# A change to a kernel

A Trainium2 kernel in raw Bass. Each change is traced through the code before it is run; then its result is given, and at the end why.

## The inputs

The reference program's inputs, by name, type and shape:

~~~text
x: float32 [8, 512, 256]
cond_256: float32 [8, 64]
cond_64: float32 [8, 64]
mask_SxS_bk1: bool [512, 512]
L0_cond_Wq: float32 [256, 256]
L0_cond_Wk: float32 [256, 256]
L0_cond_Wv: float32 [256, 256]
L0_cond_Wo: float32 [256, 256]
L0_cond_rms_scale: float32 [256]
L0_cond_Wc: float32 [512, 64]
L0_cond_bc: float32 [512]
L1_cond_rms_w: float32 [256]
L1_cond_wg_W: float32 [256, 8]
L1_cond_wg_b: float32 [8]
L1_cond_gg_W: float32 [64, 8]
L1_cond_gg_b: float32 [8]
L1_cond_W1: float32 [8, 256, 512]
L1_cond_b1: float32 [8, 512]
L1_cond_W2: float32 [8, 512, 512]
L1_cond_b2: float32 [8, 512]
L1_cond_W3: float32 [8, 512, 256]
L1_cond_b3: float32 [8, 256]
L2_cond_input_basis: float32 [64, 256]
L2_cond_mode_to_rank: float32 [64, 64]
L2_cond_output_basis: float32 [64, 256]
L3_cond_q_right: float32 [4, 64]
L3_cond_spectral_gate: float32 [1, 1, 1, 64]
~~~

## The kernel

This version passes the check below. Parts that the changes do not touch are left out, as marked.

~~~python
import numpy as np
from contextlib import ExitStack
import concourse.bass as bass
import concourse.mybir as mybir
F32 = mybir.dt.float32
F32R = mybir.dt.float32r
BF16 = mybir.dt.bfloat16
U8 = mybir.dt.uint8
I32 = mybir.dt.int32
U32 = mybir.dt.uint32
ALU = mybir.AluOpType
ACT = mybir.ActivationFunctionType
AX = mybir.AxisListType
P = 128
B, S, E = 8, 512, 256
H = 16
D = E // H
C = 64
NX = 8
M = 512
KT = E // P
ST = S // P
NT = B * ST
GH = 4
NG = H // GH
GROUPS = B * NG
PARTS = 3
FIRST_SENDS = ((0, 2, 4), (1, 3), (5,)), ((1,), (), (4,))
FIRST_KEY_SENDS = ((0, 0),), ((5, 0), (2, 1), (3, 1))
FIRST_PROJECTS = range(3, 7)
PAIRS = [(0, 0), (1, 0), (0, 1), (1, 1), (0, 2), (2, 0)]
KQ = len(PAIRS) * D
STACK_STEPS = 3
MASKED = -7.0 * 2.0 ** 125
SEEDED_HEADS = (3,), (0,), (3,), (0,)
SHIFTS = 2
FLOOR = -1.0e38
TW = 256
TT = TW // P
TOPK = 2
NTILES = B * S * TOPK // TW + NX - 1
REGION = B * S + TW
NULL_ROW = NX * REGION
LOST_ROW = NULL_ROW + TW
RW = E + 2
KB = 64
BETA = 3
HT = M // P
CW = 512
NS, NL, NY, ROWS_FIRST = 7, 4, 3, 5
QD = E // 4
W_COLS = ((0, KT * M), (KT * M, (KT + HT) * M), ((KT + HT) * M, (KT + HT) * M + HT * E))
W_ALL = W_COLS[2][1]
B_ALL = 2 * HT + E
CHUNKS = NX * W_ALL // CW
CHUNK_BUFFERS = 3
WARM = 12
MATRIX_PAUSE = 0
KNOWN = B - 2
EARLY = (KNOWN * S * TOPK - NX * (TW - 1)) // TW
LATE = NTILES - EARLY
assert EARLY % 2 == 0
HALVES = EARLY // 2, (LATE + 1) // 2
TABLE_PARTS = 5
class Signal:
    def __init__(self, sem, events, step=1):
        self.sem, self.value, n = sem, {}, 0
        for event in events:
            n += step
            self.value[event] = n
    def at(self, event):
        return self.sem, self.value[event]
class Count:
    def __init__(self, sem, stages):
        self.sem, self.value, self.n, total = sem, {}, 0, 0
        for stage, steps in stages:
            total += steps
            self.value[stage] = total
    def at(self, stage, before=0):
        return self.sem, self.value[stage] - before
class Queue:
    def __init__(self, engine):
        self.engine, self.seen = engine, {}
    def wait_ge(self, sem, value):
        if value > self.seen.get(sem.name, 0):
            self.seen[sem.name] = value
            self.engine.wait_ge(sem, value)
def chain(b, out):
    apart = 2 if b == B - 1 else 1
    if b == 0:
        out.append(("shift_rows", b))
    for st in range(ST):
# ... lines 93 to 95 left out
    for _ in range({KNOWN - 1: 11, KNOWN: 16, B - 1: 6}.get(b, 8)):
        yield
    for st in range(ST):
# ... lines 99 to 101 left out
    for _ in range({KNOWN - 1: 3, B - 1: 10}.get(b, 5)):
        yield
    out.append(("keep", b))
    for k in range(KT):
        yield
        out.append(("turn_x1", b, k))
    for st in range(ST):
        out.append(("square_x1", b, st))
        yield
    out.append(("root_x1", b))
    for _ in range(4):
        yield
    out.append(("gate", b))
    yield
    out.append(("logits", b))
    for _ in range(7 if b == B - 1 else 2):
        yield
    for step in ("gate_max", "gate_exp", "gate_norm"):
        out.append((step, b))
        for _ in range(1 if step == "gate_exp" else apart):
# ... lines 122 to 124 left out
        for _ in range(apart):
# ... lines 126 to 132 left out
        out.append(("shift_rows", b + 1))
    for _ in range(4 if b == KNOWN - 1 else 6):
        yield
    out.append(("place", b))
    yield
    out.append(("ranks", b))
    if b == B - 1:
# ... lines 140 to 142 left out
    for _ in range(2):
# ... lines 144 to 154 left out
        for st in range(ST):
# ... lines 156 to 200 left out
def attention_order(out):
    def project_steps(b):
        return [("project", b, qk, half) for qk in range(2) for half in range(2)]
    def value_steps(b):
        steps = [("project_v", b, st) for st in range(ST)]
        for n in reversed(range(STACK_STEPS if b else 0)):
            steps.insert(n + 1, ("stack", b, n))
        return steps
    def finish_steps(b):
        return [("project_o", b, st) for st in range(ST)] + [("chain", b)]
    chains, todo, rests, parted = [], [], [], []
    def work_off():
        step = todo.pop(0)
        if step[0] == "chain":
            chains.append(chain(step[1], out))
        else:
            out.append(step)
            if step[0] == "project":
                rests.append(("rest",) + step[1:])
        if todo and todo[0][0] == "stack":
            work_off()
    for half in range(2):
        for qk in range(2):
# ... lines 224 to 231 left out
        for qk, part in ((0, 0), (0, 1), (1, 0), (0, 2), (1, 2)):
            out.append(("send", qk, half, part))
    out.append(("constants",))
    out.extend(value_steps(0))
    for i in range(GROUPS + 3):
        b = i // NG
        if i % NG == 0 and b + 1 < B:
            todo[:0] = project_steps(b + 1)
# ... lines 240 to 243 left out
        for k in range(ST):
            if i % NG == 2 and k == 2 and 0 <= b - 1 < B - 1:
                todo += finish_steps(b - 1)
            g, kt = (i - 2, k - 2) if k > 1 else (i - 3, ST - 2 + k)
            for n in range(GH):
                if i < GROUPS:
                    out.append(("row", i, n, k))
                if k == 0 and n == 0 and 0 <= i - 1 < GROUPS:
                    out.append(("split_maxima", i - 1))
                if 0 <= i - 2 < GROUPS:
                    out.append(("col", i - 2, k, n))
                    if i == 2 and k % 2 == 0 and n == 2:
                        out.append(("clear", i - 2, k, 0))
                if (i, k, n) == (GROUPS + 2, 0, 2):
                    for m in range(HT):
                        out.append(("layer1", 0, m))
                if n == 2 and k % 2 == 0 and 0 <= g < GROUPS:
                    out.append(("weigh", g, kt))
                    out.append(("weigh", g, kt + 1))
                if i * ST + k in FIRST_PROJECTS and n == 1 and i < 2:
# ... lines 264 to 276 left out
                        out.append(("turn_back", i - 3))
                if (i < GROUPS or i < GROUPS + 2 and n % 2) and chains and next(chains[0], chains) is chains:
                    chains.pop(0)
            if k == 1 and 0 <= i - 1 < GROUPS:
                out.append(("maxima_rows", i - 1))
            n, step = divmod((i - 1) * ST + k, 2)
            for name, c in ((("store_chunk", n - 2), ("split_chunk", n - 1), ("fetch_chunk", n)), ())[step]:
                if 0 <= c < CHUNKS:
# ... lines 285 to 297 left out
                out.append(("stacks",))
                for layer in range(3):
                    out.append(("fetch_weights", layer, 1))
            for _ in range(2 if len(todo) > 12 else 1):
                if todo and i >= 2:
                    work_off()
    out.extend(todo)
    return chains
def expert_order(out, side, later):
    def fetch(layer, j):
        if j < NTILES:
            out.append(("fetch_weights", layer, j))
    def fetch_rows(j):
        if j < NTILES:
            out.extend((("fetch_rows", j), ("fetch_biases", j)))
    def add_output(j, tt):
        if j >= 0:
            out.append(("add", j, tt))
    def small_step(matrix):
        if next(later, out) is out and matrix:
            next(side, out)
    out.extend((("experts", "transfers"), ("fetch_biases", 2)))
    for j in range(3, ROWS_FIRST):
        fetch_rows(j)
    out.append(("quaternions",))
    fetch(0, 2)
    for j in range(NTILES):
        for m in range(HT):
            out.append(("layer2", j, m))
            small_step(m % 2 == 0)
            if (j, m) == (0, 1):
                out.extend((("experts", "engines"), ("turn", 1)))
        fetch(1, j + 2)
        add_output(j - 1, TT - 1)
        for m in range(HT):
            if j + 1 < NTILES:
                out.append(("layer1", j + 1, m))
            small_step(m == 1)
        fetch(0, j + 3)
        for tt in range(TT):
            out.append(("layer3", j, tt))
            small_step(tt == 0)
        fetch(2, j + 2)
        if j:
            fetch_rows(j - 1 + ROWS_FIRST)
        for tt in range(TT - 1):
            add_output(j, tt)
        if j + 2 < NTILES:
            out.append(("turn", j + 2))
    add_output(NTILES - 1, TT - 1)
    assert next(side, out) is out and next(later, out) is out
    for pair in range(1, B // 2 + 1):
        for step in ("ranked", "mixed"):
            if pair < B // 2:
                out.append((step, pair))
        if pair > 1:
            out.extend((("combined", 2 * pair - 2), ("combined", 2 * pair - 1)))
# ... lines 355 to 362 left out
        for st in range(ST):
# ... lines 364 to 367 left out
def stages(order, name):
    return [tuple(at) for step, *at in order if step == name]
def build(nc, d, out):
    with ExitStack() as ctx:
        _build(nc, ctx, d, out)
def _build(nc, ctx, d, out):
    V, A, G, T = nc.vector, nc.scalar, nc.gpsimd, nc.tensor
    first, second, third = [], [], []
# ... lines 376 to 378 left out
        def __init__(self):
            self.order = first
        def append(self, step):
            self.order.append(step)
        def extend(self, steps):
            self.order.extend(steps)
    writer = Writer()
    def piece_by_piece():
        for _ in range(MATRIX_PAUSE):
            yield
        for _ in pieces:
            writer.extend(side)
            side.clear()
            yield
        writer.extend(side)
        side.clear()
    def later(chains):
        for rest in chains:
            yield from rest
        for st in range(ST):
            writer.append(("project_o", B - 1, st))
            yield
        yield from chain(B - 1, writer)
    chains = attention_order(writer)
    writer.order = second
    expert_order(writer, piece_by_piece(), later(chains))
    final_order(third)
    order = first + second + third
    phase = ExitStack()
    def sb(name, shape, dt=F32):
        return phase.enter_context(nc.sbuf_tensor(name, shape, dt))
    def lasting(name, shape, dt=F32):
        return ctx.enter_context(nc.sbuf_tensor(name, shape, dt))
    bank = [ctx.enter_context(nc.psum_tensor(f"bank{i}", [P, 512], F32)) for i in range(8)]
# ... lines 413 to 421 left out
    with nc.sbuf_tensor("stacks0", [P, 2, H, S], BF16) as stacks0:
        pass
    w0 = lasting("w0", [P, W_ALL // CW, 2, CW], F32R)
    with ExitStack() as before:
        x2T = [before.enter_context(nc.sbuf_tensor(f"x2T{i}", [P, KT, S], F32)) for i in range(2)]
        fin = [before.enter_context(nc.sbuf_tensor(f"fin{i}", [P, ST, E], F32)) for i in range(2)]
        x2b = [before.enter_context(nc.sbuf_tensor(f"x2b{i}", [P, ST, E], F32)) for i in range(NL)]
# ... lines 429 to 452 left out
    logits = lasting("logits", [P, ST + 1, NX])
    ranks = lasting("ranks", [P, 2 * ST, NX])
# ... lines 455 to 465 left out
    parts = [sb(f"parts{i}", [P, 2, PARTS, S], BF16) for i in range(2)]
    rest = [sb(f"rest{i}", [P, S]) for i in range(2)]
    identb = sb("identb", [P, P], BF16)
    mneg = sb("mneg", [P, 2, ST, S], BF16)
    qst = [stacks0[:, 0], sb("qst1", [P, H, S], BF16)]
    kst = [stacks0[:, 1], sb("kst1", [P, H, S], BF16)]
    vaug = [sb(f"vaug{i}", [P, ST, H, D + 1]) for i in range(2)]
    junk = [sb(f"junk{i}", [P, S], BF16) for i in range(2)]
    rowmax = [sb(f"rowmax{i}", [P, GH, ST]) for i in range(2)]
    m2 = [sb(f"m2_{i}", [P, ST, P], BF16) for i in range(2)]
    mrow = [sb(f"mrow{i}", [GH * SHIFTS, S], BF16) for i in range(2)]
# ... lines 477 to 487 left out
    def tile_buffers(i):
        return ([sb(f"rowsT{i}_{n}", [P, KT, TW], F32R) for n in range(2)], [sb(f"hid1_{i}_{n}", [P, HT, TW], F32R) for n in range(2)],
                [sb(f"hid2_{i}_{n}", [P, HT, TW], F32R) for n in range(2)])
    biases, rows = [sb("biases0", [P, B_ALL])], [sb(f"rows{i}", [P, TT, RW]) for i in range(2)]
# ... lines 492 to 509 left out
    split_dram = nc.dram_tensor("split_parts", (B, 2, PARTS, H // 8 * P, S), BF16, kind="Internal").ap()
    modulation_dram = nc.dram_tensor("modulations", (B, 2 * E), F32, kind="Internal").ap()
    x2_dram = nc.dram_tensor("x2", (B * S + TW, E), F32, kind="Internal").ap()
    split_weights = nc.dram_tensor("split_weights", (NX, P, W_ALL // CW, 2, CW), U32, kind="Internal").ap()
    routed = nc.dram_tensor("routed", (LOST_ROW + P, RW), F32, kind="Internal").ap()
    def sem(name):
        return ctx.enter_context(nc.semaphore(name))
    def signal(name, events, step=1):
        return Signal(sem(name), events, step)
    def of(name):
        return stages(order, name)
    projects, rows_at, cols_at = of("project"), of("row"), of("col")
# ... lines 522 to 525 left out
    row_scored = signal("row_scored", rows_at)
# ... lines 527 to 559 left out
    max_found = signal("max_found", rows_at)
# ... lines 561 to 564 left out
    PICKS = {"gate_max": 1, "gate_norm": 2, "pick": 2, "picked": 2, "index": 1}
# ... lines 566 to 568 left out
    TABLE = 4, 7, 3, 4, 6
    tables = Count(sem("tables"), [(s, TABLE[s[2]] + ((0, 0, 0, 0, 5), (1, 1, 0, 0, 0))[s[1]][s[2]]) for s in order if s[0] == "table"])
    MATRIX = {"gram": 2, "eliminate": 3, "norm": 3, "unit": 1,
              "gate_quat": 1, "right": 4, "left": 2, "spread": 4, "basis_copy": 1, "basis_quat": 5, "basis_done": 1,
              "ranked": 1, "combined": 1}
    ROOT = (1,) + (4,) * BETA
    ORTHOGONAL = (2,) + ROOT[1:] + (3, 3)
    def matrix_steps(s):
        if s[0] in ("orthogonalise", "root"):
            return ORTHOGONAL[s[1]] if s[0] == "orthogonalise" else ROOT[s[2]]
        return MATRIX[s[0]] - (s[0] == "left" and s[2] == 0)
# ... lines 580 to 588 left out
    constants_made = sem("constants_made")
    lows = signal("lows", projects)
    max_split = Count(sem("max_split"), [(at, SHIFTS) for at in of("split_maxima")])
    CHOICE = {"logits": 2, "gate_max": 1, "gate_norm": 1, "pick": 3, "picked": 2, "count": 1, "ranks": 7, "slot": 1, "index": 3,
# ... lines 593 to 596 left out
    ROOTED = {"shift_rows": ST, "residual": 2 + 4 * BETA, "normalised": ST, "root_x1": 2 + 4 * BETA}
# ... lines 598 to 618 left out
    dma_quat = sem("dma_quat")
    dma_x2 = [sem(f"dma_x2_{i}") for i in range(NL)]
    dma_out = [sem(f"dma_out{i}") for i in range(2)]
    CONSTANTS = 23
    MASKS = 4
    CHANGED = 2 * NTILES
    N_ENDS = NX
    N_SMALL, N_COND, N_WO, N_QUAT = 9, 4, 2 * GH, 7
    PREPARED = 1 + KT + 3
    misc_stages = ("project", "project_v", "modulation", "maxima_rows", "project_o", "turn_x1", "gate", "place", "gram",
                   "eliminate", "turn", "mixed", "combined", "turn_x2")
    misc_users = [s for s in order if s[0] in misc_stages and s[:2] != ("project_v", 0)]
    misc_place = {s: n for n, s in enumerate(misc_users)}
    col_place = {at: n for n, at in enumerate(cols_at)}
    row_place = {at: n for n, at in enumerate(rows_at)}
    seeded = signal("seeded", [(gi, kt, hh) for gi, kt, hh in cols_at if gi and hh in SEEDED_HEADS[kt]])
# ... lines 635 to 637 left out
    outs_place = {at: n for n, at in enumerate(of("layer3"))}
    def evicted(step):
        name, *at = step
        at = tuple(at)
        if name in ("gram", "eliminate", "combined"):
            return matrix.at(step, 1 if name == "gram" else 0)
        return {"project": rests, "project_v": v_ready, "modulation": gains, "maxima_rows": max_rows, "project_o": o_ready,
                "turn_x1": x1T_ready, "gate": logits_ready, "place": ranks_ready, "mixed": mixed_ready, "turn": rows_split,
                "turn_x2": x2T_whole, "last": summed}[name].at(at)
    def misc_bank(step):
        n = misc_place[step]
        return bank[6 + n % 2], n >= 2 and evicted(misc_users[n - 2])
    def value_bank(b, st):
        if b == 0:
            return bank[3 + st // 2][:, st % 2 * E:(st % 2 + 1) * E], False
        ps, freed = misc_bank(("project_v", b, st))
        return ps[:, 0:E], freed
    def hidden_bank(step):
        n = hidden_place[step]
        if n < 4:
            return bank[n], False
        name, *at = hidden_users[n - 4]
        freed = summed.at(tuple(at)) if name == "last" else rectified.at((int(name[-1]), *at))
        return bank[n % 4], freed
    LAST_GROUP = GROUPS - 1
    def chunk_stored(c):
        return dma_split[c % CHUNK_BUFFERS], 16 * (c // CHUNK_BUFFERS + 1)
    def layer_loaded(layer, j):
        return dma_layer[layer][j % 2], 16 * (j // 2 + 1 + (j % 2 == 0))
    def biases_loaded(j):
        return dma_biases[j % NS], 16 * (j // NS + 1)
    def weights_of(j, layer, a, b):
        chunk, first = divmod(W_COLS[layer][0] + a, CW)
        return [w[j % 2][:, chunk, n, first:first + b - a] for n in range(2)]
    def last_product(layer, j):
        return multiplied[layer].at((j, (HT, HT, TT)[layer] - 1))
    def stacks_loaded(queue, b, half):
        if b == 0:
            queue.wait_ge(dma_first[half], 2 * 16 * len(PAIRS))
        else:
            for qk in range(2):
                queue.wait_ge(dma_stack[qk], 16 * len(PAIRS) * b)
    def first_rows(qk, half, part, r):
        assert PAIRS[r][qk] == part
        return ((qst, kst)[qk][0][r:KQ:len(PAIRS), half * (H // 2):(half + 1) * (H // 2), :], parts[qk][:, half, part, :])
    def last_col(b):
        return col_scored.at((b * NG + NG - 1, ST - 1, GH - 1))
    def weighed_all(gi):
        return weighed.at((gi, ST - 1))
# ... lines 687 to 689 left out
    def wide(a):
        return a.unsqueeze(2).to_broadcast([P, ST, NX])
    oh, eq = (gt[:, 4], gt[:, 5]), gt[:, 3]
    def serial(queue, count):
        def step(op, *args, **kw):
            if count.n:
                queue.wait_ge(count.sem, count.n)
            op(*args, **kw).then_inc(count.sem, 1)
            count.n += 1
        return step
    def first_guess(step, O, y, v):
        step(O.tensor_scalar, y.bitcast(I32), v.bitcast(I32), -0.5, float(0x5f3759df), ALU.mult, ALU.add)
    def better_guess(step, O, y, v, tmp):
        step(O.tensor_tensor, tmp, y, y, ALU.mult)
        step(O.tensor_tensor, tmp, tmp, v, ALU.mult)
        step(O.tensor_scalar, tmp, tmp, -0.5, 1.5, ALU.mult, ALU.add)
        step(O.tensor_tensor, y, y, tmp, ALU.mult)
    def inverse_rms(step, O, sums):
        step(O.tensor_scalar, sums[:, 1], sums[:, 0], 1.0 / E, 1e-6, ALU.mult, ALU.add)
        first_guess(step, O, sums[:, 3], sums[:, 1])
        for _ in range(BETA):
            better_guess(step, O, sums[:, 3], sums[:, 1], sums[:, 2])
    def projections_over(queue):
        queue.wait_ge(*v_projected.at((B - 1, ST - 1)))
        queue.wait_ge(*lows.at(projects[-1]))
        for qk in range(2):
            queue.wait_ge(dma_parts[qk], 32 * (B - 1))
    def stacks_over(queue):
        queue.wait_ge(*last_col(B - 1))
        queue.wait_ge(*max_found.at((LAST_GROUP, GH - 1, ST - 1)))
        queue.wait_ge(*max_turned.at((LAST_GROUP,)))
    def attention_over(queue):
        queue.wait_ge(*max_found.at((LAST_GROUP, GH - 1, ST - 1)))
        queue.wait_ge(*weighed_all(LAST_GROUP))
        queue.wait_ge(*normal.at((LAST_GROUP,)))
        for c in range(CHUNKS - CHUNK_BUFFERS, CHUNKS):
            queue.wait_ge(*chunk_stored(c))
    def sync_program(engine):
        sp = Queue(engine)
        start = nc.sync.dma_start
        def load_x(b):
            if b >= 2:
                sp.wait_ge(*v_projected.at((b - 2, ST - 1)))
            start(xT[b % 2][:, :, :], xT_dram[:, b * S:(b + 1) * S].rearrange("(k p) s -> p k s", p=P)).then_inc(dma_x[b % 2], 16)
        def load_gain(b):
            if b >= 2:
                sp.wait_ge(*rooted.at(("normalised", b - 2)))
            sp.wait_ge(dma_modulations, 16)
            start(gain_shift[b % 2][:, :], modulation_dram[b:b + 1].to_broadcast([P, 2 * E])).then_inc(dma_gain[b % 2], 16)
        def load_xin(b):
            if b >= 2:
                sp.wait_ge(*rooted.at(("normalised", b - 2)))
            start(xin[b % 2][:, :, :], x_dram[b * S:(b + 1) * S, :].rearrange("(j p) e -> p j e", p=P)).then_inc(dma_xin[b % 2], 16)
# ... lines 743 to 749 left out
        for step in order:
            name, *at = step
            if name == "send":
                qk, half, part = at
                sp.wait_ge(*(high, middle, lows)[part].at((0, qk, half)))
                for r in FIRST_SENDS[qk][part]:
                    start(*first_rows(qk, half, part, r)).then_inc(dma_first[half], 16)
            elif name == "part" and at[0]:
                b, qk, half = at
                sp.wait_ge(*lows.at((b, qk, half)))
                start(split_dram[b, qk][:, half * P:(half + 1) * P, :].rearrange("n p s -> p n s"),
                      parts[qk][:, half]).then_inc(dma_parts[qk], 16)
            elif name == "stack":
                b, n = at
                for qk in range(2):
                    sp.wait_ge(dma_parts[qk], 32 * b)
                    if b >= 2:
                        sp.wait_ge(*last_col(b - 2))
                    for r in range(n, len(PAIRS), STACK_STEPS):
                        start((qst, kst)[qk][b % 2][r:KQ:len(PAIRS), :, :].rearrange("d (a h) s -> d a (h s)", a=2),
                              split_dram[b, qk, PAIRS[r][qk]].rearrange("(a d h) s -> d a (h s)", a=2, d=D)).then_inc(dma_stack[qk], 16)
            elif name == "project_v":
                b, st = at
                if st == ST - 1 and b + 2 < B:
# ... lines 774 to 791 left out
            elif name == "prepare":
                sp.wait_ge(constants_made, CONSTANTS)
                start(routed[NULL_ROW:NULL_ROW + TW, :].rearrange("(t p) c -> p t c", p=P), empty[:, :, :]).then_inc(dma_pad, 16)
                start(x2_dram[B * S:, :].rearrange("(t p) c -> p t c", p=P), empty[:, :, 0:E]).then_inc(dma_pad, 16)
            elif name == "maxima_rows":
                gi, = at
                b = gi // NG
                sp.wait_ge(*max_rows.at((gi,)))
                if b >= 2:
                    sp.wait_ge(*last_col(b - 2))
                start(qst[b % 2][KQ:KQ + SHIFTS, gi % NG * GH:(gi % NG + 1) * GH, :], mrow[gi % 2][:, :]).then_inc(dma_mrow[gi % 2], 16)
            elif name == "pads":
                sp.wait_ge(*gate_pool.at(("ranks", B - 1)))
                for x in range(NX):
                    row = nc.sync.value_load(ends[0:1, x:x + 1], min_val=0, max_val=NULL_ROW - TW)
                    start(routed[bass.ds(row, TW), :].rearrange("(t p) c -> p t c", p=P), empty[:, :, :]).then_inc(dma_ends, 16)
            elif name == "fetch_chunk":
                c, = at
# ... lines 810 to 902 left out
    def tensor_program(engine):
        pe = Queue(engine)
        def take(bank_and_signal):
            ps, freed = bank_and_signal
            if freed:
                pe.wait_ge(*freed)
            return ps
        def products(ps, weights, factors):
            for k, (w, x) in enumerate(zip(weights, factors)):
                for n, (p, q) in enumerate(((0, 0), (0, 1), (1, 0))):
                    product = T.matmul(ps, w[p], x[q], start=(k == 0 and n == 0), stop=(k == len(weights) - 1 and n == 2))
            return product
        def side_stage(step):
            name, *at = step
            if name == "gram":
                ps = take(misc_bank(step))
                pe.wait_ge(dma_small, 16 * N_SMALL)
                T.matmul(ps[0:KB, 0:KB], raw[:, 0], raw[:, 0], start=True, stop=True).then_inc(side_pe.sem, 1)
            elif name == "eliminate":
                j, = at
                ps = take(misc_bank(step))
                pe.wait_ge(ident_made, 2)
                pe.wait_ge(*matrix.at(("eliminate", j - 1) if j else ("gram",)))
                pe.wait_ge(constants_made, CONSTANTS)
                T.matmul(ps[:, 0:2 * KB], ident[:, j:j + 1].to_broadcast([P, P]), elim[:, :],
                         start=True, stop=True).then_inc(side_pe.sem, 1)
            elif name == "mixed":
                pair, = at
                ps = take(misc_bank(step))
                pe.wait_ge(*matrix.at(("ranked", pair)))
                T.matmul(ps[:, 0:E], mtrT[:, :], rcob[pair % 2][:, 0], start=True, stop=True).then_inc(side_pe.sem, 1)
            elif name == "combined":
                b, = at
                ps = take(misc_bank(step))
                pe.wait_ge(*mixed_ready.at((b // 2,)))
                pe.wait_ge(padded, 2)
                pe.wait_ge(dma_quat, 16 * N_QUAT)
                for k in range(KT):
                    product = T.matmul(ps[:, k * E:(k + 1) * E], basis[:, b % 2, k * P:(k + 1) * P], rcob[b // 2 % 2][:, 1],
                                       start=True, stop=True)
                product.then_inc(side_pe.sem, 1)
        pe.wait_ge(ident_made, 2)
        for _ in range(WARM):
            T.matmul(bank[0][:, 0:P], ident[:, :], ident[:, :], start=True, stop=True)
        for step in order:
# ... lines 948 to 957 left out
            elif name == "project_v":
# ... lines 959 to 962 left out
                for k in range(KT):
                    product = T.matmul(ps, xT[b % 2][:, k, st * P:(st + 1) * P], wv[:, k, :],
                                       start=(k == 0), stop=(k == KT - 1))
                product.then_inc(v_projected.sem, 1)
            elif name == "modulation":
                ps = take(misc_bank(step))
                pe.wait_ge(prepared, PREPARED)
                pe.wait_ge(dma_cond, 16 * N_COND)
                pe.wait_ge(constants_made, CONSTANTS)
                T.matmul(ps[0:B, :], condS[:, :], wc, start=True, stop=True).then_inc(modulated.sem, 1)
            elif name == "row":
                gi, hh, st = at
                b, h = gi // NG, gi % NG * GH + hh
                n = row_place[gi, hh, st]
                if n >= 3:
                    pe.wait_ge(*max_found.at(rows_at[n - 3]))
                stacks_loaded(pe, b, h // (H // 2))
                T.matmul(bank[n % 3][:, :], qst[b % 2][0:KQ, h, st * P:(st + 1) * P], kst[b % 2][0:KQ, h, :],
                         start=True, stop=True).then_inc(row_scored.sem, 1)
            elif name == "col":
                gi, kt, hh = at
                b, h = gi // NG, gi % NG * GH + hh
                n = col_place[gi, kt, hh]
                ps = bank[3 + n % 2]
                seed = (gi, kt, hh) in seeded.value
                if seed:
                    pe.wait_ge(*seeded.at((gi, kt, hh)))
                else:
                    pe.wait_ge(*(exped.at(cols_at[n - 2]) if n >= 2 else v_ready.at((0, ST - 1))))
                pe.wait_ge(dma_mrow[gi % 2], 16 * (gi // 2 + 1))
                pe.wait_ge(constants_made, CONSTANTS)
                limit = seed or (gi, kt, hh) in cleared.value
                product = T.matmul(ps[:, :], kst[b % 2][0:KQ + SHIFTS, h, kt * P:(kt + 1) * P], qst[b % 2][0:KQ + SHIFTS, h, :],
                                   start=not seed, stop=limit, skip_group_check=seed)
                if not limit:
                    pe.wait_ge(masks_made, MASKS)
                    product = T.matmul(ps[:, :], identb[:, :], mneg[:, 1, kt, :], start=False, stop=True)
                product.then_inc(col_scored.sem, 1)
            elif name == "weigh":
                gi, kt = at
# ... lines 1003 to 1118 left out
    def scalar_program(engine):
        act = Queue(engine)
        def square(sums, src, n):
            if n >= 2:
                act.wait_ge(squares.sem, n - 1)
            A.activation(squared[n % 2][:, :], src, ACT.Square, accum_out=sums).then_inc(squares.sem, 1)
        for step in order:
# ... lines 1126 to 1161 left out
            elif name == "maxima_rows":
                gi, = at
                ps, _ = misc_bank(step)
                act.wait_ge(*max_turned.at((gi,)))
                if gi >= 2:
                    act.wait_ge(dma_mrow[gi % 2], 16 * (gi // 2))
                A.activation(mrow[gi % 2][:, :], ps[0:GH * SHIFTS, :], ACT.Copy).then_inc(max_rows.sem, 1)
            elif name == "col":
                gi, kt, hh = at
                n = col_place[gi, kt, hh]
                act.wait_ge(*col_scored.at((gi, kt, hh)))
                if n >= len(pt):
                    act.wait_ge(*weighed.at(cols_at[n - len(pt)][:2]))
                A.activation(pt[n % len(pt)][:, :], bank[3 + n % 2][:, :], ACT.Exp, scale=float(D) ** -0.5).then_inc(exped.sem, 1)
                after = cols_at[n + 2] if n + 2 < len(cols_at) else None
                if after in seeded.value:
                    act.wait_ge(masks_made, MASKS)
                    act.wait_ge(*exped.at((gi, kt, hh)))
                    A.activation(bank[3 + n % 2][:, :], mneg[:, 1, after[1], :], ACT.Copy).then_inc(seeded.sem, 1)
            elif name == "project_o":
# ... lines 1182 to 1280 left out
    def vector_program(engine):
# ... lines 1282 to 1285 left out
        def gate_step(op, *args, **kw):
            op(*args, **kw).then_inc(gate_dve.sem, 1)
            gate_n[0] += 1
        def side_stage(step):
# ... lines 1290 to 1346 left out
            elif name == "right":
                i, = at
                R = (((0, 1), (1, 1), (2, 1), (3, 1)), ((1, -1), (0, 1), (3, -1), (2, 1)),
# ... lines 1350 to 1353 left out
            elif name == "left":
                i, k = at
                L = (((0, 1), (1, -1), (2, -1), (3, -1)), ((1, 1), (0, 1), (3, -1), (2, 1)),
# ... lines 1357 to 1389 left out
        def over_tiles(a, n):
            return a.unsqueeze(1).to_broadcast([P, n, NX])
        def over_experts(a, n):
            return a.unsqueeze(2).to_broadcast([P, n, NX])
        for step in order:
# ... lines 1395 to 1429 left out
            elif name == "row":
                gi, hh, st = at
                n = row_place[gi, hh, st]
                dve.wait_ge(*row_scored.at((gi, hh, st)))
                dve.wait_ge(masks_made, 1)
                if n >= 2:
                    dve.wait_ge(max_found.sem, n - 1)
                if gi >= 2:
                    dve.wait_ge(*max_split.at((gi - 2,)))
                V.tensor_tensor_reduce(junk[n % 2][:, :], bank[n % 3][:, :], mneg[:, 0, st, :], 1.0, FLOOR, ALU.add, ALU.max,
                                       rowmax[gi % 2][:, hh, st:st + 1]).then_inc(max_found.sem, 1)
            elif name == "split_maxima":
                gi, = at
                found = rowmax[gi % 2][:, :, :]
                first_part, second_part = (m2[gi % 2][:, :, k * GH:(k + 1) * GH].rearrange("p s h -> p h s") for k in range(SHIFTS))
                dve.wait_ge(constants_made, CONSTANTS)
                dve.wait_ge(*max_found.at((gi, GH - 1, ST - 1)))
                if gi >= 2:
                    dve.wait_ge(*max_turned.at((gi - 2,)))
                V.tensor_copy(first_part, found).then_inc(max_split.sem, 1)
                dve.wait_ge(*max_split.at((gi,), 1))
                V.tensor_tensor(second_part, found, first_part, ALU.subtract).then_inc(max_split.sem, 1)
            elif name == "clear":
                gi, kt, hh = at
                pr = pt[col_place[gi, kt, hh] % len(pt)]
                dve.wait_ge(*exped.at((gi, kt, hh)))
                dve.wait_ge(masks_made, MASKS)
                V.scalar_tensor_tensor(pr[:, :], mneg[:, 1, kt, :], -MASKED, pr[:, :], ALU.add, ALU.min).then_inc(cleared.sem, 1)
# ... lines 1458 to 1612 left out
    def gpsimd_program(engine):
# ... lines 1614 to 1617 left out
        made = [0]
        def constant(op, *args, **kw):
            if made[0]:
                pool.wait_ge(constants_made, made[0])
            op(*args, **kw).then_inc(constants_made, 1)
            made[0] += 1
        G.memset(ident[:, :], 0.0).then_inc(ident_made, 1)
        pool.wait_ge(ident_made, 1)
        G.affine_select(out=ident[:, :], in_=ident[:, :], compare_op=ALU.not_equal, fill=1.0, base=0, pattern=[[-1, P]],
                        channel_multiplier=1).then_inc(ident_made, 1)
        for i in range(2):
            constant(G.memset, vaug[i][:, :, :, D:D + 1], 1.0)
        constant(G.memset, kst[0][KQ:KQ + SHIFTS, :, :], -1.0)
        pool.wait_ge(constants_made, made[0])
        for step in order:
            name, *at = step
# ... lines 1634 to 1638 left out
                                ALU.subtract).then_inc(lows.sem, 1)
            elif name == "constants":
                pool.wait_ge(*lows.at((0, 1, 1)))
                constant(G.memset, kst[1][KQ:KQ + SHIFTS, :, :], -1.0)
                for i in range(2):
                    constant(G.memset, m2[i][:, :, :], 0.0)
                constant(G.memset, elim[:, :], 0.0)
# ... lines 1646 to 1787 left out
def kernel(**inputs):
# ... lines 1789 to 1794 left out
    def columns(b):
        return b.reshape(NX, M // P, P).transpose(0, 2, 1)
    def pairs(c):
        return c.reshape(B // 2, 2 * C).T
    def by_halves(m):
        return m.reshape(E, 2, H // 2, D).transpose(0, 1, 3, 2).reshape(E, E)
    def rows_of(m):
        return m.reshape(NX, m.shape[1] // P, P, m.shape[2]).transpose(0, 2, 1, 3).reshape(NX, P, -1)
    arrays = {
# ... lines 1804 to 1817 left out
    d = {n[3:]: nc.dram_tensor(n, v.shape, mybir.dt.from_np(v.dtype), kind="ExternalInput").ap()
         for n, v in arrays.items()}
    out = nc.dram_tensor("out", (B * S, E), F32, kind="ExternalOutput").ap()
# ... lines 1821 to 1824 left out
~~~

## The check

Each version is built for the chip and then run in the instruction-level simulator with its race detector on. The run must end, and the outputs must be finite and agree with the reference within bounds. A version can fail by a data race, a semaphore race, a deadlock, NaN or inf, wrong values, a read of memory that it has not written, or a refusal by the build. The simulator fills memory that was never written with NaN and refuses most reads of bytes that still belong to an earlier tile.

## Change 1, to the kernel above

~~~diff
--- before.py
+++ after.py
@@ -1,3 +1,4 @@
+import struct
 import numpy as np
 from contextlib import ExitStack
 import concourse.bass as bass
@@ -27,11 +28,16 @@
 PARTS = 3
 FIRST_SENDS = ((0, 2, 4), (1, 3), (5,)), ((1,), (), (4,))
 FIRST_KEY_SENDS = ((0, 0),), ((5, 0), (2, 1), (3, 1))
-FIRST_PROJECTS = range(3, 7)
+FIRST_PROJECTS = range(2, 6)
 PAIRS = [(0, 0), (1, 0), (0, 1), (1, 1), (0, 2), (2, 0)]
 KQ = len(PAIRS) * D
+ROW_PAIRS = 4
+KR = ROW_PAIRS * D
+ROW_HEADS = (0, 2, 1, 3)
+ROW_BANKS = (0, 1, 2, 7)
 STACK_STEPS = 3
 MASKED = -7.0 * 2.0 ** 125
+TWO_MINUS_ONES = struct.unpack("<f", struct.pack("<I", 0xBF80BF80))[0]
 SEEDED_HEADS = (3,), (0,), (3,), (0,)
 SHIFTS = 2
 FLOOR = -1.0e38
@@ -56,6 +62,8 @@
 CHUNK_BUFFERS = 3
 WARM = 12
 MATRIX_PAUSE = 0
+ONE_BANK = ("project", "project_v", "modulation", "maxima_rows", "project_o", "turn_x1", "gate", "place")
+APART = 2
 KNOWN = B - 2
 EARLY = (KNOWN * S * TOPK - NX * (TW - 1)) // TW
 LATE = NTILES - EARLY
@@ -85,7 +93,35 @@
         if value > self.seen.get(sem.name, 0):
             self.seen[sem.name] = value
             self.engine.wait_ge(sem, value)
-def chain(b, out):
+def slot_of(h):
+    g, hh = divmod(h, GH)
+    return hh // 2 * (H // 2) + g * (GH // 2) + hh % 2
+def pair_rows(half, r):
+    if r < ROW_PAIRS:
+        first, step = half * KR + r, ROW_PAIRS
+    else:
+        first, step = (KR, KR // 2)[half] + r - ROW_PAIRS, len(PAIRS) - ROW_PAIRS
+    return slice(first, first + (D - 1) * step + 1, step)
+def shift_rows_of(half):
+    return slice(0, SHIFTS) if half else slice(KQ, KQ + SHIFTS)
+def bank_free(order):
+    cols = 0
+    for step in reversed(order):
+        if step[0] in ONE_BANK:
+            return False
+        if step[0] in ("layer1", "layer2", "layer3"):
+            return True
+        cols += step[0] == "col"
+        if cols == APART:
+            return True
+    return True
+def bank_read(order):
+    last = next(step[0] for step in reversed(order) if step[0] in ONE_BANK + ("logits", "ranks"))
+    return last not in ("gate", "place")
+def chain(b, out, attention=False):
+    def bank():
+        while attention and not bank_free(out.order):
+            yield
     apart = 2 if b == B - 1 else 1
     if b == 0:
         out.append(("shift_rows", b))
@@ -104,6 +140,7 @@
     out.append(("keep", b))
     for k in range(KT):
         yield
+        yield from bank()
         out.append(("turn_x1", b, k))
     for st in range(ST):
         out.append(("square_x1", b, st))
@@ -111,6 +148,7 @@
     out.append(("root_x1", b))
     for _ in range(4):
         yield
+    yield from bank()
     out.append(("gate", b))
     yield
     out.append(("logits", b))
@@ -133,6 +171,7 @@
         out.append(("shift_rows", b + 1))
     for _ in range(4 if b == KNOWN - 1 else 6):
         yield
+    yield from bank()
     out.append(("place", b))
     yield
     out.append(("ranks", b))
@@ -212,12 +251,12 @@
     def work_off():
         step = todo.pop(0)
         if step[0] == "chain":
-            chains.append(chain(step[1], out))
+            chains.append(chain(step[1], out, True))
         else:
             out.append(step)
             if step[0] == "project":
                 rests.append(("rest",) + step[1:])
-        if todo and todo[0][0] == "stack":
+        if todo and todo[0][0] in ("stack", "chain"):
             work_off()
     for half in range(2):
         for qk in range(2):
@@ -233,6 +272,7 @@
             out.append(("send", qk, half, part))
     out.append(("constants",))
     out.extend(value_steps(0))
+    first_rows = [(i, hh, st) for n in range(2) for i in range(2) for st in range(ST) for hh in (2 * n, 2 * n + 1)]
     for i in range(GROUPS + 3):
         b = i // NG
         if i % NG == 0 and b + 1 < B:
@@ -245,10 +285,15 @@
             if i % NG == 2 and k == 2 and 0 <= b - 1 < B - 1:
                 todo += finish_steps(b - 1)
             g, kt = (i - 2, k - 2) if k > 1 else (i - 3, ST - 2 + k)
+            if 2 <= i < GROUPS:
+                out.append(("rows", i, k))
             for n in range(GH):
-                if i < GROUPS:
-                    out.append(("row", i, n, k))
-                if k == 0 and n == 0 and 0 <= i - 1 < GROUPS:
+                if i < 2:
+                    found = first_rows[(i * ST + k) * GH + n]
+                    out.extend((("one_row", *found), ("row", *found)))
+                elif i < GROUPS:
+                    out.append(("row", i, ROW_HEADS[n], k))
+                if n == 0 and ((i, k) == (1, 2) or k == 0 and 2 <= i <= GROUPS):
                     out.append(("split_maxima", i - 1))
                 if 0 <= i - 2 < GROUPS:
                     out.append(("col", i - 2, k, n))
@@ -257,7 +302,7 @@
                 if (i, k, n) == (GROUPS + 2, 0, 2):
                     for m in range(HT):
                         out.append(("layer1", 0, m))
-                if n == 2 and k % 2 == 0 and 0 <= g < GROUPS:
+                if n == 1 and k % 2 == 0 and 0 <= g < GROUPS:
                     out.append(("weigh", g, kt))
                     out.append(("weigh", g, kt + 1))
                 if i * ST + k in FIRST_PROJECTS and n == 1 and i < 2:
@@ -277,8 +322,10 @@
                         out.append(("turn_back", i - 3))
                 if (i < GROUPS or i < GROUPS + 2 and n % 2) and chains and next(chains[0], chains) is chains:
                     chains.pop(0)
-            if k == 1 and 0 <= i - 1 < GROUPS:
-                out.append(("maxima_rows", i - 1))
+                if n == 1 and k % 2 and i >= 2 and todo and todo[0][0] != "project" and bank_read(out.order):
+                    work_off()
+                if (i, k, n) == (1, 2, 2) or (k, n) == (0, 3) and 2 <= i <= GROUPS:
+                    out.append(("maxima_rows", i - 1))
             n, step = divmod((i - 1) * ST + k, 2)
             for name, c in ((("store_chunk", n - 2), ("split_chunk", n - 1), ("fetch_chunk", n)), ())[step]:
                 if 0 <= c < CHUNKS:
@@ -298,9 +345,8 @@
                 out.append(("stacks",))
                 for layer in range(3):
                     out.append(("fetch_weights", layer, 1))
-            for _ in range(2 if len(todo) > 12 else 1):
-                if todo and i >= 2:
-                    work_off()
+            if todo and i >= 2 and (k or i > GROUPS) and bank_read(out.order):
+                work_off()
     out.extend(todo)
     return chains
 def expert_order(out, side, later):
@@ -619,7 +665,7 @@
     dma_quat = sem("dma_quat")
     dma_x2 = [sem(f"dma_x2_{i}") for i in range(NL)]
     dma_out = [sem(f"dma_out{i}") for i in range(2)]
-    CONSTANTS = 23
+    CONSTANTS = 29
     MASKS = 4
     CHANGED = 2 * NTILES
     N_ENDS = NX
@@ -628,7 +674,14 @@
     misc_stages = ("project", "project_v", "modulation", "maxima_rows", "project_o", "turn_x1", "gate", "place", "gram",
                    "eliminate", "turn", "mixed", "combined", "turn_x2")
     misc_users = [s for s in order if s[0] in misc_stages and s[:2] != ("project_v", 0)]
-    misc_place = {s: n for n, s in enumerate(misc_users)}
+    row_steps = [n for n, s in enumerate(order) if s[0] in ("one_row", "rows")]
+    turn_place = {s: n for n, s in enumerate(order)}
+    misc_home, last_user = {}, {}
+    for n, s in enumerate(misc_users):
+        home = 6 if row_steps[0] < turn_place[s] < row_steps[-1] else 6 + n % 2
+        misc_home[s], last_user[home] = (home, last_user.get(home)), s
+        if turn_place[s] < row_steps[0]:
+            before_rows_user = last_user.get(7)
     col_place = {at: n for n, at in enumerate(cols_at)}
     row_place = {at: n for n, at in enumerate(rows_at)}
     seeded = signal("seeded", [(gi, kt, hh) for gi, kt, hh in cols_at if gi and hh in SEEDED_HEADS[kt]])
@@ -645,8 +698,10 @@
                 "turn_x1": x1T_ready, "gate": logits_ready, "place": ranks_ready, "mixed": mixed_ready, "turn": rows_split,
                 "turn_x2": x2T_whole, "last": summed}[name].at(at)
     def misc_bank(step):
-        n = misc_place[step]
-        return bank[6 + n % 2], n >= 2 and evicted(misc_users[n - 2])
+        home, user = misc_home[step]
+        if home == 7 and user == before_rows_user and turn_place[step] > row_steps[-1]:
+            return bank[home], max_found.at(rows_at[-1])
+        return bank[home], user and evicted(user)
     def value_bank(b, st):
         if b == 0:
             return bank[3 + st // 2][:, st % 2 * E:(st % 2 + 1) * E], False
@@ -676,10 +731,10 @@
             queue.wait_ge(dma_first[half], 2 * 16 * len(PAIRS))
         else:
             for qk in range(2):
-                queue.wait_ge(dma_stack[qk], 16 * len(PAIRS) * b)
+                queue.wait_ge(dma_stack[qk], 2 * 16 * len(PAIRS) * b)
     def first_rows(qk, half, part, r):
         assert PAIRS[r][qk] == part
-        return ((qst, kst)[qk][0][r:KQ:len(PAIRS), half * (H // 2):(half + 1) * (H // 2), :], parts[qk][:, half, part, :])
+        return ((qst, kst)[qk][0][pair_rows(half, r), half * (H // 2):(half + 1) * (H // 2), :], parts[qk][:, half, part, :])
     def last_col(b):
         return col_scored.at((b * NG + NG - 1, ST - 1, GH - 1))
     def weighed_all(gi):
@@ -766,8 +821,10 @@
                     if b >= 2:
                         sp.wait_ge(*last_col(b - 2))
                     for r in range(n, len(PAIRS), STACK_STEPS):
-                        start((qst, kst)[qk][b % 2][r:KQ:len(PAIRS), :, :].rearrange("d (a h) s -> d a (h s)", a=2),
-                              split_dram[b, qk, PAIRS[r][qk]].rearrange("(a d h) s -> d a (h s)", a=2, d=D)).then_inc(dma_stack[qk], 16)
+                        for half in range(2):
+                            start((qst, kst)[qk][b % 2][pair_rows(half, r), half * (H // 2):(half + 1) * (H // 2), :],
+                                  split_dram[b, qk, PAIRS[r][qk]][half * P:(half + 1) * P, :].rearrange("(d h) s -> d h s", d=D)
+                                  ).then_inc(dma_stack[qk], 16)
             elif name == "project_v":
                 b, st = at
                 if st == ST - 1 and b + 2 < B:
@@ -799,7 +856,11 @@
                 sp.wait_ge(*max_rows.at((gi,)))
                 if b >= 2:
                     sp.wait_ge(*last_col(b - 2))
-                start(qst[b % 2][KQ:KQ + SHIFTS, gi % NG * GH:(gi % NG + 1) * GH, :], mrow[gi % 2][:, :]).then_inc(dma_mrow[gi % 2], 16)
+                sp.wait_ge(constants_made, CONSTANTS)
+                for half in range(2):
+                    first, n = slot_of(gi % NG * GH + half * GH // 2), SHIFTS * GH // 2
+                    start(qst[b % 2][shift_rows_of(half), first:first + GH // 2, :],
+                          mrow[gi % 2][half * n:(half + 1) * n, :]).then_inc(dma_mrow[gi % 2], 16)
             elif name == "pads":
                 sp.wait_ge(*gate_pool.at(("ranks", B - 1)))
                 for x in range(NX):
@@ -912,6 +973,17 @@
                 for n, (p, q) in enumerate(((0, 0), (0, 1), (1, 0))):
                     product = T.matmul(ps, w[p], x[q], start=(k == 0 and n == 0), stop=(k == len(weights) - 1 and n == 2))
             return product
+        def row_product(gi, hh, st):
+            b, half, at_slot = gi // NG, hh // 2, slot_of(gi % NG * GH + hh)
+            n = row_place[gi, hh, st]
+            if n >= len(ROW_BANKS):
+                pe.wait_ge(*max_found.at(rows_at[n - len(ROW_BANKS)]))
+            elif ROW_BANKS[n] == 7:
+                pe.wait_ge(*evicted(before_rows_user))
+            stacks_loaded(pe, b, half)
+            rows = slice(half * KR, (half + 1) * KR)
+            T.matmul(bank[ROW_BANKS[n % len(ROW_BANKS)]][:, :], qst[b % 2][rows, at_slot, st * P:(st + 1) * P],
+                     kst[b % 2][rows, at_slot, :], start=True, stop=True).then_inc(row_scored.sem, 1)
         def side_stage(step):
             name, *at = step
             if name == "gram":
@@ -970,18 +1042,16 @@
                 pe.wait_ge(dma_cond, 16 * N_COND)
                 pe.wait_ge(constants_made, CONSTANTS)
                 T.matmul(ps[0:B, :], condS[:, :], wc, start=True, stop=True).then_inc(modulated.sem, 1)
-            elif name == "row":
-                gi, hh, st = at
-                b, h = gi // NG, gi % NG * GH + hh
-                n = row_place[gi, hh, st]
-                if n >= 3:
-                    pe.wait_ge(*max_found.at(rows_at[n - 3]))
-                stacks_loaded(pe, b, h // (H // 2))
-                T.matmul(bank[n % 3][:, :], qst[b % 2][0:KQ, h, st * P:(st + 1) * P], kst[b % 2][0:KQ, h, :],
-                         start=True, stop=True).then_inc(row_scored.sem, 1)
+            elif name == "one_row":
+                row_product(*at)
+            elif name == "rows":
+                gi, st = at
+                for hh in ROW_HEADS:
+                    row_product(gi, hh, st)
             elif name == "col":
                 gi, kt, hh = at
-                b, h = gi // NG, gi % NG * GH + hh
+                b, at_slot = gi // NG, slot_of(gi % NG * GH + hh)
+                stack = slice(0, P) if hh // 2 else slice(0, KQ + SHIFTS)
                 n = col_place[gi, kt, hh]
                 ps = bank[3 + n % 2]
                 seed = (gi, kt, hh) in seeded.value
@@ -989,10 +1059,10 @@
                     pe.wait_ge(*seeded.at((gi, kt, hh)))
                 else:
                     pe.wait_ge(*(exped.at(cols_at[n - 2]) if n >= 2 else v_ready.at((0, ST - 1))))
-                pe.wait_ge(dma_mrow[gi % 2], 16 * (gi // 2 + 1))
+                pe.wait_ge(dma_mrow[gi % 2], 2 * 16 * (gi // 2 + 1))
                 pe.wait_ge(constants_made, CONSTANTS)
                 limit = seed or (gi, kt, hh) in cleared.value
-                product = T.matmul(ps[:, :], kst[b % 2][0:KQ + SHIFTS, h, kt * P:(kt + 1) * P], qst[b % 2][0:KQ + SHIFTS, h, :],
+                product = T.matmul(ps[:, :], kst[b % 2][stack, at_slot, kt * P:(kt + 1) * P], qst[b % 2][stack, at_slot, :],
                                    start=not seed, stop=limit, skip_group_check=seed)
                 if not limit:
                     pe.wait_ge(masks_made, MASKS)
@@ -1164,7 +1234,7 @@
                 ps, _ = misc_bank(step)
                 act.wait_ge(*max_turned.at((gi,)))
                 if gi >= 2:
-                    act.wait_ge(dma_mrow[gi % 2], 16 * (gi // 2))
+                    act.wait_ge(dma_mrow[gi % 2], 2 * 16 * (gi // 2))
                 A.activation(mrow[gi % 2][:, :], ps[0:GH * SHIFTS, :], ACT.Copy).then_inc(max_rows.sem, 1)
             elif name == "col":
                 gi, kt, hh = at
@@ -1436,12 +1506,13 @@
                     dve.wait_ge(max_found.sem, n - 1)
                 if gi >= 2:
                     dve.wait_ge(*max_split.at((gi - 2,)))
-                V.tensor_tensor_reduce(junk[n % 2][:, :], bank[n % 3][:, :], mneg[:, 0, st, :], 1.0, FLOOR, ALU.add, ALU.max,
+                V.tensor_tensor_reduce(junk[n % 2][:, :], bank[ROW_BANKS[n % len(ROW_BANKS)]][:, :], mneg[:, 0, st, :], 1.0, FLOOR, ALU.add, ALU.max,
                                        rowmax[gi % 2][:, hh, st:st + 1]).then_inc(max_found.sem, 1)
             elif name == "split_maxima":
                 gi, = at
-                found = rowmax[gi % 2][:, :, :]
-                first_part, second_part = (m2[gi % 2][:, :, k * GH:(k + 1) * GH].rearrange("p s h -> p h s") for k in range(SHIFTS))
+                found = rowmax[gi % 2][:, :, :].rearrange("p (a u) s -> p a u s", a=2)
+                split = m2[gi % 2][:, :, 0:GH * SHIFTS].rearrange("p s (a k u) -> p a k u s", a=2, k=SHIFTS)
+                first_part, second_part = (split[:, :, k] for k in range(SHIFTS))
                 dve.wait_ge(constants_made, CONSTANTS)
                 dve.wait_ge(*max_found.at((gi, GH - 1, ST - 1)))
                 if gi >= 2:
@@ -1621,13 +1692,19 @@
                 pool.wait_ge(constants_made, made[0])
             op(*args, **kw).then_inc(constants_made, 1)
             made[0] += 1
+        def shift_constants(i):
+            halves = [slice(half * (H // 2), (half + 1) * (H // 2)) for half in range(2)]
+            for stacks in (kst, qst):
+                constant(G.memset, stacks[i][0:KR // 2, halves[1], :].bitcast(F32), 0.0)
+            for half in range(2):
+                constant(G.memset, kst[i][shift_rows_of(half), halves[half], :].bitcast(F32), TWO_MINUS_ONES)
         G.memset(ident[:, :], 0.0).then_inc(ident_made, 1)
         pool.wait_ge(ident_made, 1)
         G.affine_select(out=ident[:, :], in_=ident[:, :], compare_op=ALU.not_equal, fill=1.0, base=0, pattern=[[-1, P]],
                         channel_multiplier=1).then_inc(ident_made, 1)
         for i in range(2):
             constant(G.memset, vaug[i][:, :, :, D:D + 1], 1.0)
-        constant(G.memset, kst[0][KQ:KQ + SHIFTS, :, :], -1.0)
+        shift_constants(0)
         pool.wait_ge(constants_made, made[0])
         for step in order:
             name, *at = step
@@ -1639,7 +1716,7 @@
                                 ALU.subtract).then_inc(lows.sem, 1)
             elif name == "constants":
                 pool.wait_ge(*lows.at((0, 1, 1)))
-                constant(G.memset, kst[1][KQ:KQ + SHIFTS, :, :], -1.0)
+                shift_constants(1)
                 for i in range(2):
                     constant(G.memset, m2[i][:, :, :], 0.0)
                 constant(G.memset, elim[:, :], 0.0)
@@ -1797,7 +1874,7 @@
     def pairs(c):
         return c.reshape(B // 2, 2 * C).T
     def by_halves(m):
-        return m.reshape(E, 2, H // 2, D).transpose(0, 1, 3, 2).reshape(E, E)
+        return m.reshape(E, NG, 2, GH // 2, D).transpose(0, 2, 4, 1, 3).reshape(E, E)
     def rows_of(m):
         return m.reshape(NX, m.shape[1] // P, P, m.shape[2]).transpose(0, 2, 1, 3).reshape(NX, P, -1)
     arrays = {
~~~

### Trace

1. The hunks, in order.
 - Constants: `KR = 64`, `ROW_HEADS`, `ROW_BANKS = (0, 1, 2, 7)`, `TWO_MINUS_ONES`, `ONE_BANK`, `APART`, and `FIRST_PROJECTS` one earlier.
 - Helpers `slot_of`, `pair_rows`, `shift_rows_of`, `bank_free`, `bank_read`.
 - `chain` gains waits of order before `turn_x1`, `gate`, `place`.
 - `attention_order`: new `one_row`/`rows` steps, and moved `split_maxima`, `weigh`, `maxima_rows`, `work_off`.
 - `CONSTANTS` 23 to 29. `misc_home` puts side work in bank 6 during the rows.
 - `dma_stack` and `dma_mrow` thresholds double, and their DMAs are halved.
 - The PE row and col operand slices change. DVE's bank and `m2` layout change.
 - Pool runs `shift_constants`. The host column order changes.

2. Stack rows. `pair_rows(0, r)`: r=0..3 gives r, r+4, ..., covering 0..63; r=4,5 gives 64 or 65, step 2, covering 64..95. Half 1: r=0..3 covers 64..127 (r=3: 67 to 127, slice end 128); r=4,5 starts at 32 or 33, covering 32..63. Shifts sit at 96..97 and at 0..1. Does col read unwritten bytes? Half 0 reads 0:98, all written. Half 1 reads 0:128, where rows 2..31 come only from `stacks[i][0:KR // 2, halves[1], :]`, zeroed for both `kst` and `qst`. The PE's `constants_made` wait precedes this read.

3. Are the constants ordered with the DMAs? For `kst` the -1 memset follows the zero memset through `constant`'s wait. For `qst` half 1 rows 0..1 are zeroed by Pool and then written by the maxima DMA, which now has `sp.wait_ge(constants_made, CONSTANTS)`. Pair DMAs touch rows 32 and up in half 1, and 0..95 in half 0: disjoint from every memset. Each `shift_constants` makes 2 + 2 increments, twice, so 23 - 2 + 8 = 29. The bit pattern 0xBF80BF80 is two bf16 values of -1.0, and the last dimension is 512 bf16, an even count for fp32.

4. Head mapping. `by_halves` yields column half*128 + d*8 + g*2 + u. `slot_of(4g+2a+u)` is 8a+2g+u. For b=0, `parts[:, half]` partition d*8+slot goes to row d of the 16 and slot. For later batches `"(d h) s -> d h s"` with 16 and 8 does the same. Head 6 (g=1, hh=2): slot 10, host column half 1, g=1, u=0. They agree.

5. Maxima layout. `m2` columns are a*4+k*2+u. `mrow` rows 0..3 are half 0 (k,u), sent to `[2 rows, 2 slots, 512]`; rows 4..7 are half 1 at slot 8+2g. Two DMAs give 32 per group and parity: gi=0 waits 32, gi=2 waits 64, and ACT before rewriting waits 32*(gi//2). Equal.

6. `dma_stack`: 6 pairs, 2 halves, 16 each is 192 per batch and qk; the wait is 192*b. Could stack 2 meet a wait meant for stack 1? Stack 2 waits `last_col(0)`, and PE issues rows of batch 1 (i=4), with their wait, before that column (i=5). It closes by that issue order on PE.

7. Row order. For i<2 the 32 entries run heads 0,1 of groups 0 and 1, then heads 2,3. (0,3,3) has index 23, at (i,k,n)=(1,1,3); `split_maxima(0)` is at (1,2,0). Group 1 ends at index 31, and its split is at (2,0,0). From i=2 each group ends on head 3, k=3, so `max_found.at((gi, GH-1, ST-1))` is still the latest. PE emits `rows` in `ROW_HEADS` order, the same as DVE's `row` steps, so signal values match.

8. Row banks. n=0,1,2 use fresh banks; n=3 uses bank 7 and waits `evicted(before_rows_user)`. n=4 waits row 0, and a middle n waits n-4. At `rows`(i,k) the waits concern (i,k-1), whose DVE steps stand earlier. Half 0 and half 1 sit in different row tiles; the Trainium skill's PSUM page says different row tiles must not write one bank at once. Consecutive products use different banks, and a bank returns only after its DVE read. The 64:128 operands on both sides start at 64, a legal tile start.

9. Numerics: the rows use four of six products. The dropped ones are terms of second-residual size. The maximum is only a shift shared by the numerator and the denominator of the softmax, while col keeps all six. No value fault.

10. `weigh` at n=1. At (i,2,1) it takes kt 0 and 1, whose columns ended at (i,1,3). At (i,0,1) it takes kt 2 and 3 of group i-3, ended at (i-1,3,3). The clears are at (2,0,2) and (2,2,2), each before its weigh. Fine.

11. Single bank 6. Does PE ever wait for an eviction standing later in the order? `gate` is evicted by the later `logits` step. `bank_read` holds `work_off` back between them. But `maxima_rows` at (0,3) has no such guard. If a chain emitted `gate` exactly at (0,3), PE would wait for `logits_ready` at `maxima_rows`, while ACT's `maxima_rows`, ahead of `logits`, would wait for that product: a cycle. Whether this phase occurs depends on the yields in the partly left out `chain` (old lines 93 to 95, 99 to 101, 122 to 132). `place`/`ranks` has the same shape. `work_off` at k=0's end is excluded explicitly, so the (0,3) spot has been thought of, but the printed lines do not fix the phase.

12. Bank 7 after the rows. The first user waits `max_found.at(rows_at[-1])`. PE has already issued all four last products at `rows`(31,3). A side step whose DVE eviction stands between those rows could cycle. Finish work of batch 6 is queued at i=30, k=2, with slots at the end of k=2, at k=3 n=1, at the end of k=3, then (31,1,1), so its four projections can be gone before (31,3). Batch 5's chain position is partly unseen.

13. Chain delay. `bank_free` needs two cols; one comes at each n, so delays are a yield or two. In the expert order a layer step precedes each `small_step`, so it returns True unless a shared-bank step follows. `bank_read`'s `next` has no default, but projects already stand in the order when it is first called.

14. Weighing: layouts, counters, constants and thresholds close. The riskiest new access is the `qst` rows 0..1 write over zeroed bytes, closed by the added `constants_made` wait. What stays open is the phase of `gate`/`place` against `maxima_rows`, which would be a deadlock. No printed line produces it, so a pass is forecast, with deadlock as the main alternative.

Verdict before the run: it passes the check (chance of passing: 70 in 100).

### Result

The version passed the check. It also gave the right result on a Trainium2 chip.

## Why change 1 passed

A near version deadlocked:

~~~text
DeadlockException: Deadlock detected!
simulate(): machine quiescent with 42 timeline(s) still parked — deadlock:
  core 0 I-10157: parked on SemWait { wait: SyncWait { sync_type: semaphore, id: 103, ant_name: Some("row_scored"), wait_mode: sem_ge_imm, wait_value: Some(177), wait_reg: None }, receive_overhead_ns: 11 }
  core 0 I-13979: parked on SemWait { wait: SyncWait { sync_type: semaphore, id: 128, ant_name: Some("ranks_ready"), wait_mode: sem_ge_imm, wait_value: Some(1), wait_reg: None }, receive_overhead_ns: 8 }
[cut]
~~~

From that version to this one:

~~~diff
--- before.py
+++ after.py
@@ -116,4 +116,7 @@
             return True
     return True
+def bank_read(order):
+    last = next(step[0] for step in reversed(order) if step[0] in ONE_BANK + ("logits", "ranks"))
+    return last not in ("gate", "place")
 def chain(b, out, attention=False):
     def bank():
@@ -320,5 +323,5 @@
                 if (i < GROUPS or i < GROUPS + 2 and n % 2) and chains and next(chains[0], chains) is chains:
                     chains.pop(0)
-                if n == 1 and k % 2 and i >= 2 and todo and todo[0][0] != "project":
+                if n == 1 and k % 2 and i >= 2 and todo and todo[0][0] != "project" and bank_read(out.order):
                     work_off()
                 if (i, k, n) == (1, 2, 2) or (k, n) == (0, 3) and 2 <= i <= GROUPS:
@@ -343,5 +346,5 @@
                 for layer in range(3):
                     out.append(("fetch_weights", layer, 1))
-            if todo and i >= 2 and (k or i > GROUPS):
+            if todo and i >= 2 and (k or i > GROUPS) and bank_read(out.order):
                 work_off()
     out.extend(todo)
~~~

During the row phase `misc_home` gives every side user bank 6. On PE, each user then waits for the previous user's eviction: `return bank[home], user and evicted(user)`. For `place`, that eviction is `ranks_ready`, produced by the later `ranks` step. A new bank user between the two is dangerous if ACT waits for its product before `ranks`. PE stops ahead of that product, while ACT meets that user ahead of the `ranks` step that evicts `place`.

The near version shows this with `project_v` (3, 3). One timeline waits for `row_scored` 177. Group 11 starts at 11*16 = 176, so that is the first row of (11, k=0). Another waits for `ranks_ready` 1, the first `place`. Likely the first is DVE; for `ranks_ready` both PE and Pool's `ranks` step wait. The order is `place` at (10, 3, 1), then the mid-k `work_off` at the same n putting `project_v` (3, 3) in bank 6, and then `ranks` at (10, 3, 2), ahead of `rows`(11, 0). The message does not name the inserted step.

The end-of-k call now also needs `bank_read(out.order)`, false while `gate` or `place` is the last bank user without its `logits` or `ranks`. The mid-k call has the same test. The deciding rule, an in-order wait cycle, comes from code and message.

The trace in hindsight. The forecast was right. Step 11 decided it: it found that one shared bank makes PE wait for an eviction later in the order, described the cycle, noted that `place`/`ranks` has the same shape, and named `bank_read` as the guard on `work_off`.

Step 11's open doubt, `maxima_rows` at (0, 3) without that guard, and step 12's, a side step between the last rows, are not met in this schedule: the simulator run ended. Both rested on left-out lines of `chain`, and other yield counts are not run. Step 11's remark that the (0, 3) spot "has been thought of" was a guess. The chip run, reported separately, gave the right result.

To carry over. When side work is reduced from two PSUM banks to one, check every place that can insert a bank user between a product and the step that evicts it, and whether PE work that the evicting engine needs first is that user's product or is queued behind it.
